# A change to a kernel

A Trainium2 kernel in raw Bass. Each change is traced through the code before it is run; then its result is given, and at the end why.

## The inputs

The reference program's inputs, by name, type and shape:

~~~text
x: float32 [16, 256, 320]
ctx_2048: float32 [16, 256, 512]
fside_S_0: float32 [256]
L0_xattn_Wq: float32 [320, 320]
L0_xattn_Wk: float32 [512, 320]
L0_xattn_Wv: float32 [512, 320]
L0_xattn_Wk_ip: float32 [512, 320]
L0_xattn_Wv_ip: float32 [512, 320]
L0_xattn_Wout: float32 [320, 320]
L0_xattn_bout: float32 [320]
L1_xattn_W_q: float32 [320, 320]
L1_xattn_W_k: float32 [512, 320]
L1_xattn_W_v: float32 [512, 320]
L1_xattn_W_k_ip: float32 [512, 320]
L1_xattn_W_v_ip: float32 [512, 320]
L1_xattn_W_out: float32 [320, 320]
L1_xattn_b_out: float32 [320]
~~~

## The kernel

This version passes the check below. Parts that the changes do not touch are left out, as marked.

~~~python
from contextlib import ExitStack
import concourse.bass as bass
from concourse import mybir
F32 = mybir.dt.float32
F32R = mybir.dt.float32r
I32 = mybir.dt.int32
ALU = mybir.AluOpType
ACT = mybir.ActivationFunctionType
AX = mybir.AxisListType
B, S, C, CD, H, D = 16, 256, 320, 512, 20, 16
T = 256
HG = 4
NGRP = H // HG
SLOT = 32
CK, CC = 112, (0, 112, 208)
TWICE = 3 * CK - C
CO, TWICE_O = (0, 112, 209), 3 * CK - C - 1
MT = [(0, 112), (112, 112), (224, 96)]
OF_GROUP = ((0,), (0, 1), (1,), (1, 2), (2,))
KC = CD // 128
Q_PARTS = (0, 1, 0)
K_PARTS = (0, 0, 1)
KQ, KM = 65, 65
STACKS = 2 * len(Q_PARTS)
LEAD, ROWS = 11, 2
SCALE = float(D) ** -0.5
EPS = 1e-12
ROOT_STEPS, ROOT_SEED = 12, float(0x5f3759df)
NP = 8
S1, G1 = B * H, B * NGRP
T0, T1 = -2 * H, 2 * S1 + 4 * H
NT0, NI0, NV0, TRK0 = 77, T - 77, D + 1, KM + 4
NT, NI, NV, TRK1 = T - 4, 4, D + 6, KM + 2
N2 = NT - 128
NIP = B * NI
NS, NZ = 4, 6
AT0 = dict(q=(-9, -5, -1), k=(-8, -4, 0), spill=(-7, -3, 1), x_in=-22, xts=-14, c_in=-15, cts=-1, tl=2, norm=3, g0=3, tpt=4,
           sem=6, v=(10, 14, 18), xb_in=53, num=44, hst=49, htl=50, om=(64, 67), y=(65, 68), yt=(72, 73), out=69, out_t=74)
AT1 = dict(q=(0, 4, 9), k=(1, 5, 10), spill=(2, 6, 11), x_in=-22, xts=-9, c_in=-15, ctn=-4, cts=-2, v=(6, 8), gr=(12, 13), gl=(13, 14),
           kbd=9, scm=17, vip_in=38, vip=46, cmb=48, rs=((48, 49, 50, 51, 52, 53), (48, 49, 50, 51, 52, 53)), inv=56, f0=60, f2=61, sub=64, tx=65, sum=68, f1=71,
           ptt=72, hst=(74, 76), htl=(75, 77), om=(78, 82), y=(79, 83), out=84, xb_in=66)
NORM, ONCE = -9, -6
ROOTS = tuple(range(2 * H, 2 * H + 32, 4))
FILL0, WV0, WO0 = 4 - H, (-7 - H, -3 - H), -8
WQ_IN, WQ_HI, WQ_LO = S1 - 39, S1 - 35, S1 - 34
WK_IN, WK_HI, WK_LO = S1 - 38, S1 - 33, S1 - 32
WV_IN, WV_HI, WV_LO = S1 - 28, S1 - 24, S1 - 23
WO_IN, WO_HI, WO_LO = S1 + 28, S1 + 32, S1 + 33
MASKS_IN, SMALL, PADS, SEL_IN = S1 - 21, S1 - 19, S1 - 30, S1 - 16
ONES_OF = (S1 - 18, S1 + 2)
def of0(t, off):
    b, r = divmod(t - off, H)
    return b + 1 if r == 0 and 0 <= b + 1 < B else None
def of1(t, off):
    return of0(t - S1, off)
def both(t, off0, off1):
    return [b for b in (of0(t, off0), None if of1(t, off1) is None else B + of1(t, off1)) if b is not None]
def due_group(t, off, lo=0, hi=2 * G1):
    g, r = divmod(t - off, HG)
    return g if r == 0 and lo <= g < hi else None
def stacked(b):
    return 16 * STACKS * b + (16 if b > B else 0)
def mrows(g):
    return 16 * (g // 2 + 1)
class Ring:
    def __init__(self, banks):
        self.banks, self.freed, self.until, self.bank = banks, [None] * len(banks), [T0] * len(banks), {}
    def take(self, key, freed, until, among):
        n = min(range(among), key=lambda i: self.until[i])
        free, self.freed[n], self.until[n] = self.freed[n], freed, until
        self.bank[key] = self.banks[n]
        return self.bank[key], free
def product(e, out, pairs):
    for n, (lhs, rhs) in enumerate(pairs):
        ins = e.matmul(out, lhs, rhs, start=(n == 0), stop=(n == len(pairs) - 1))
    return ins
def product3(e, out, lhs, rhs, cut_l, cut_r, chunks):
    return product(e, out, [(cut_l(lhs[i], c), cut_r(rhs[j], c)) for c in range(chunks) for i, j in ((0, 0), (1, 0), (0, 1))])
def semaphores(nc, ctx, names):
    return {n: ctx.enter_context(nc.semaphore("s_" + n)) for n in names.split()}
def whole(w_dr):
    return w_dr.rearrange("(k p) n -> p k n", p=128)
def build(nc, ctx, a, parts_h, sel_h, rows_h, vall, x1, x1_t, out):
    def tiles(stack):
        def sb(name, shape, dt=F32):
            return stack.enter_context(nc.sbuf_tensor(name, shape, dt))
        def pair(name, shape):
            return sb(name + "H", shape, F32R), sb(name + "L", shape, F32R)
        return sb, pair
    with ExitStack() as raw:
        sb, _ = tiles(raw)
        WQR, WKR, WVR, WOR = ([sb(f"{n}R{i}", [128, k, C]) for i in range(2)] for n, k in (("WQ", 3), ("WK", KC), ("WV", KC), ("WO", 3)))
    sb, pair = tiles(ctx)
    WQ, WK, WV, WO = pair("WQ", [128, 3, C]), pair("WK", [128, KC, C]), pair("WV", [128, KC, C]), pair("WO", [128, 3, C])
    IDENT, MASK, HALF = sb("IDENT", [128, 128]), sb("MASK", [128, 2]), sb("HALF", [128, NIP])
    XT, XTS = sb("XT", [128, 3, S]), pair("XTS", [128, 3, S])
    CT, CTS = sb("CT", [128, KC, T]), pair("CTS", [128, KC, T])
    QKF, PARTS = sb("QKF", [128, 3, 2 * S]), sb("PARTS", [128, 3, 2, 2 * S], F32R)
    QS, KS = sb("QS", [TRK0, H, S], F32R), sb("KS", [TRK0, H, T], F32R)
    MX, MN, NH = sb("MX", [128, 2, 2, 2 * HG]), sb("MN", [128, 2, 2, 4 * HG], F32R), sb("NH", [128, 2, 8 * HG])
    P, PVS = sb("P", [128, NP, 2 * S]), sb("PVS", [128, 2 * S])
    HS, HT, XB = sb("HS", [128, 2, C + 1]), pair("HT", [128, 3, S]), sb("XB", [128, 2, C])
    VB = sb("VB", [128, 2, 2, H, SLOT])
    KIP, RN = sb("KIP", [128, 3, NIP]), sb("RN", [128, 2, NIP])
    ZS = [sb(f"ZS{k}", [128, S]) for k in range(3)]
    with ExitStack() as first:
        sb, pair = tiles(first)
        with ExitStack() as raw:
            WVIR = [raw.enter_context(nc.sbuf_tensor(f"WVIR{i}", [128, KC, C], F32)) for i in range(2)]
        WVI = pair("WVI", [128, KC, C])
        VA, TA, ST = sb("VA", [NT0, 2, H, SLOT]), sb("TA", [128, 2, 2 * S]), sb("ST", [128, 2, 2 * S])
        SN, TMP = sb("SN", [128, 2, 2, NI0]), sb("TMP", [128, 2, 2, NI0])
        G0, TP, TPT, TPM = sb("G0", [NT0, T]), sb("TP", [128, 2, NT0]), sb("TPT", [NT0, S]), sb("TPM", [128, 4, 2])
        ON0 = sb("ON0", [128, 2, 2, 2, H * NV0])
        YT = sb("YT", [128, 3, S])
        R1, IPONE = sb("R1", [128, 2, 2, H]), sb("IPONE", [128, H])
    with ExitStack() as second:
        sb, pair = tiles(second)
        PH, KMASK, KBD = sb("PH", [128, NS, 2 * S], F32R), sb("KMASK", [128, 8, 4]), sb("KBD", [128, 3, 8, 4])
        VMASK, E21 = sb("VMASK", [80, C]), sb("E21", [128, SLOT])
        sb("in_wvi", [128, 32])
        SC, RZ = sb("SC", [128, 3, 2, 80]), sb("RZ", [128, 2, H])
        sb("in_va", [128, 118])
        VIP = sb("VIP", [80, 2, C + 1])
        PM, ZP = sb("PM", [128, 2, 2 * S]), sb("ZP", [128, 2, 2 * S])
        GH, GL = sb("GH", [128, 2, 3, 128], F32R), sb("GL", [128, 2, 3, 128], F32R)
# ... lines 127 to 129 left out
        PT, FM = sb("PT", [80, S]), sb("FM", [128, 3, 2, H])
    ZS += [PVS[:, S:2 * S]]
    def bank(name):
        return ctx.enter_context(nc.psum_tensor(name, [128, 512], F32))
    NAT = [bank(f"NAT{k}") for k in range(2)]
    TR = [bank(f"TR{k}") for k in range(2)]
    PV = bank("PV")
    ring = Ring([bank(f"MISC{k}") for k in range(2)] + [bank("GP")])
    GP = ring.banks[2]
    def take(key, freed, t, slots=None):
        return ring.take(key, freed, t + (slots or (1.3 if t < S1 else 0.8)), 3 if t < S1 - 2 else 2)
    flat = P[:, :, :].rearrange("p r n -> p (r n)")
    ki_raw, vi_raw = (flat[:, n:n + KC * C].rearrange("p (k n) -> p k n", n=C) for n in (0, KC * C))
    CIP, SQ = (flat[:, n:n + KC * NIP].rearrange("p (k n) -> p k n", n=NIP) for n in (2 * KC * C, 2 * KC * C + KC * NIP))
    ONES, VALL = flat[:, 3072:3200], flat[0:NIP, 3200:3200 + C]
# ... lines 145 to 150 left out
    FILLS = 6
    block = ctx.enter_context(nc.Block())
    def of_v(b):
        return 3 * min(b, B) + 2 * max(b - B, 0)
    def heads_of(b):
        return ON1[:, b % 2, :, :].rearrange("p a (h s) -> p a h s", s=NV)
    def tr_free(e, s):
        if s >= 2:
            e.wait_ge(q["sum"] if s - 2 < S1 else q["exp"], s - 1)
    def root_step(e, b, n):
        z, y, w = NRM[:, 0, :, :], NRM[:, 1, :, :], NRM[:, 2, :, :]
# ... lines 162 to 175 left out
        elif n % 3 == 1:
            e.scalar_tensor_tensor(w, w, -0.5, y, ALU.mult, ALU.mult).then_inc(q["nrm"], 1)
        else:
            e.scalar_tensor_tensor(y, w, 1.5, y, ALU.add, ALU.mult).then_inc(q["nrm"], 1)
    def parts_low(e, b, m):
        mn, w = MT[m][1], S + T if b < B else S + NT
        e.tensor_tensor(PARTS[0:mn, m, 1, 0:w], QKF[0:mn, m, 0:w], PARTS[0:mn, m, 0, 0:w].bitcast(F32), ALU.subtract).then_inc(q["qk_lo"], 1)
    @block.tensor
    def _(e):
        for t in range(T0, T1):
            for off, lo, hi, width in ((HG + 4, 0, G1, 4), (HG + 5, G1, 2 * G1, 2)):
                g = due_group(t, off, lo, hi)
                if g is not None:
                    k, free = take(("on", g), (q["on"], g + 1), t, 0.5)
                    e.wait_ge(*free)
                    e.wait_ge(q["pvs"], g + 1)
                    for i in range(width):
                        ins = e.transpose(k[:, i * 128:(i + 1) * 128], PVS[:, i * 128:(i + 1) * 128], IDENT[:, :])
                    ins.then_inc(q["ont"], 1)
            b = of0(t, AT0["hst"])
            if b is not None:
                for i in range(2):
                    k, free = take(("hst", b, i), (q["ht_lo"], 2 * b + i + 1), t, 1.5 + 0.2 * i)
                    e.wait_ge(*free)
                    if i == 0:
                        e.wait_ge(q["hs"], b + 1)
                    for c, c0 in enumerate(CO):
                        ins = e.transpose(k[0:CK, c * 128:(c + 1) * 128], HS[:, i, c0:c0 + CK], IDENT[:, :])
                    ins.then_inc(q["hst"], 1)
            b = of0(t, AT0["sem"])
            if b is not None:
                k, free = take(("sn", b), (q["sn"], b + 1), t, 0.6)
# ... lines 208 to 305 left out
            for m, off in enumerate(AT1["k"]):
                b = of1(t, off)
                if b is not None:
                    (m0, mn), k = MT[m], ring.bank["qk", B + b, m]
                    if m == 0:
                        if b == 0:
                            e.wait_ge(q["w1_lo"], 2)
                        e.wait_ge(q["ct_lo"], B + b + 1)
                    product3(e, k[0:mn, S:S + NT], WK, CTS, lambda w, c: w[:, c, m0:m0 + mn], lambda x, c: x[:, c, 0:NT], KC).then_inc(q["qk"], 1)
            b = of1(t, AT1["ptt"])
            if b is not None:
# ... lines 317 to 321 left out
                ins.then_inc(q["ptt"], 1)
            for i, off in enumerate(AT1["hst"]):
                b = of1(t, off)
                if b is not None:
                    k, free = take(("hst", B + b, i), (q["ht_lo"], 2 * (B + b) + i + 1), t, 1.4)
                    e.wait_ge(*free)
                    if i == 0:
                        e.wait_ge(q["tx"], b + 1)
                        e.wait_ge(q["pt"], b + 1)
                        e.wait_ge(q["vip"], b + 1)
                    for c, c0 in enumerate(CO):
                        e.matmul(k[0:CK, c * 128:(c + 1) * 128], HS[:, i, c0:c0 + CK], IDENT[:, :], start=True, stop=False, is_transpose=True)
                        ins = e.matmul(k[0:CK, c * 128:(c + 1) * 128], VIP[:, b % 2, c0:c0 + CK], PT[:, i * 128:(i + 1) * 128], start=False, stop=True)
                    ins.then_inc(q["hst"], 1)
            for i in range(2):
                for b in both(t, AT0["om"][i], AT1["om"][i]):
                    k, free = take(("om", b, i), (q["y"], 2 * b + i + 1), t, 1.4)
                    e.wait_ge(*free)
                    if i == 0 and b == 0:
                        e.wait_ge(q["w_lo"], 4)
                    if i == 0 and b == B:
                        e.wait_ge(q["w1_lo"], 4)
                    e.wait_ge(q["ht_lo"], 2 * b + i + 1)
                    product3(e, k[:, 0:C], HT, WO, lambda x, c: x[0:CK, c, i * 128:(i + 1) * 128],
                             lambda w, c: w[0:CK, c, :], 3).then_inc(q["om"], 1)
            for i, off in enumerate(AT0["yt"]):
                b = of0(t, off)
                if b is not None:
                    k, free = take(("yt", b, i), (q["yts"], 2 * b + i + 1), t)
                    e.wait_ge(*free)
                    e.wait_ge(q["y"], 2 * b + i + 1)
                    for c, c0 in enumerate(CC):
                        ins = e.transpose(k[0:CK, c * 128:(c + 1) * 128], XB[:, i, c0:c0 + CK], IDENT[:, :])
                    ins.then_inc(q["yt"], 1)
            for m in range(3):
                for b in both(t, AT0["q"][m], AT1["q"][m]):
                    m0, mn = MT[m]
                    k, free = take(("qk", b, m), (q["qk_hi"], 3 * b + m + 1), t, 2.3 if b < B else 1.8)
                    if free:
                        e.wait_ge(*free)
                    if m == 0:
                        if b == 0:
                            e.wait_ge(q["w_lo"], 1)
                        if b == B:
                            e.wait_ge(q["w1_lo"], 1)
                        e.wait_ge(q["xt_lo"], 3 * (b + 1))
                    product3(e, k[0:mn, 0:S], WQ, XTS, lambda w, c: w[0:CK, c, m0:m0 + mn], lambda x, c: x[0:CK, c, :], 3)
            b = of0(t, AT0["tl"])
            if b is not None:
                k, free = take(("tl", b), (q["texp"], b + 1), t, 1.6)
# ... lines 372 to 404 left out
            for n, off in enumerate(AT1["v"]):
                b = of1(t, off)
                if b is not None:
# ... lines 408 to 410 left out
                    if b == 0 and n == 0:
                        e.wait_ge(q["w1_lo"], 3)
                    product3(e, k[0:w_n, 0:C], CTS, WV, lambda x, c: x[:, c, t0:t0 + w_n], lambda y, c: y[:, c, :], KC).then_inc(q["vm"], 1)
            for n, off in enumerate(AT1["gr"]):
# ... lines 415 to 451 left out
    def _(e):
# ... lines 453 to 458 left out
        for t in range(T0, T1):
# ... lines 460 to 468 left out
            if g is not None:
                b, hg = divmod(g - G1, NGRP)
                if g == G1:
                    e.wait_ge(q["hs"], B)
                if b >= 2 and hg == 0:
                    e.wait_ge(q["tx"], b - 1)
                e.wait_ge(q["ont"], g + 1)
                e.copy(heads_of(b)[:, :, HG * hg:HG * hg + HG, :],
                       ring.bank["on", g][:, 0:256].rearrange("p (v h s) -> p v h s", v=2, s=SLOT)[:, :, :, 0:NV]).then_inc(q["on"], 1)
            b = of0(t, AT0["hst"])
            if b is not None:
                for i in range(2):
                    if b:
                        e.wait_ge(q["om"], 2 * (b - 1) + i + 1)
                    e.wait_ge(q["hst"], 2 * b + i + 1)
                    e.copy(HT[0][0:CK, :, i * 128:(i + 1) * 128],
                           ring.bank["hst", b, i][0:CK, 0:384].rearrange("p (c q) -> p c q", c=3)).then_inc(q["ht_hi"], 1)
            b = of0(t, AT0["sem"])
            if b is not None:
                if b >= 2:
# ... lines 489 to 540 left out
            if b is not None:
                if b == 0:
                    e.wait_ge(q["store_t"], 48 * B)
                else:
                    e.wait_ge(q["hst"], 2 * (B + b))
                e.wait_ge(q["ptt"], b + 1)
                e.copy(PT[:, :], ring.bank["ptt", b][0:80, 0:S]).then_inc(q["pt"], 1)
            for i in range(2):
                b = of1(t, AT1["hst"][i])
                if b is not None:
                    b += B
                    if b:
                        e.wait_ge(q["om"], 2 * (b - 1) + i + 1)
                    e.wait_ge(q["hst"], 2 * b + i + 1)
                    e.copy(HT[0][0:CK, :, i * 128:(i + 1) * 128],
                           ring.bank["hst", b, i][0:CK, 0:384].rearrange("p (c q) -> p c q", c=3)).then_inc(q["ht_hi"], 1)
            for i, off in enumerate(AT0["yt"]):
                b = of0(t, off)
                if b is not None:
                    if b and i == 0:
                        e.wait_ge(q["store_t"], 48 * b)
                    e.wait_ge(q["yt"], 2 * b + i + 1)
                    e.copy(YT[0:CK, :, i * 128:(i + 1) * 128],
                           ring.bank["yt", b, i][0:CK, 0:384].rearrange("p (c q) -> p c q", c=3)).then_inc(q["yts"], 1)
            b = of1(t, AT1["scm"])
            if b is not None:
                if b == 0:
# ... lines 568 to 572 left out
            for c in range(3):
                for b in both(t, AT0["xts"] + c, AT1["xts"] + c):
                    if b == 0:
                        continue
# ... lines 577 to 579 left out
                    e.copy(XTS[0][0:CK, c, :], XT[0:CK, c, :]).then_inc(q["xt_hi"], 1)
            b = of0(t, AT0["cts"])
            if b is not None:
                if b:
# ... lines 584 to 603 left out
            if b is not None:
                e.wait_ge(*((q["stm"], b) if b else (q["g0z"], 1)))
                e.wait_ge(q["g0"], b + 1)
                e.mul(G0[:, NT0:T], ring.bank["g0", b][0:NT0, 0:NI0], 0.5).then_inc(q["g0s"], 1)
# ... lines 608 to 611 left out
            for n, off in enumerate(AT0["v"]):
                b = of0(t, off)
                if b is not None:
# ... lines 615 to 622 left out
                    if n == 1:
                        e.mul(dst, src, IPONE[:, 0:1]).then_inc(q["v"], 1)
                    else:
                        e.copy(dst, src).then_inc(q["v"], 1)
# ... lines 627 to 659 left out
            if t == WO0:
                e.wait_ge(q["clear"], 2)
                e.wait_ge(q["w_o"], 64)
                e.copy(WO[0][0:CK, :, :], WOR[1][0:CK, :, :]).then_inc(q["w_hi"], 1)
            if t == ONCE:
                e.wait_ge(q["once"], 1)
# ... lines 666 to 670 left out
            if t == WQ_HI:
                e.wait_ge(q["w1_q"], 48)
                e.wait_ge(q["clear1"], 1)
                e.copy(WQ[0][0:CK, :, :], WQR[1][0:CK, :, :]).then_inc(q["w1_hi"], 1)
            if t == WK_HI:
                e.wait_ge(q["w1_k"], 16)
                e.copy(WK[0][:, :, :], WKR[1][:, :, :]).then_inc(q["w1_hi"], 1)
            if t == WV_HI:
                e.wait_ge(q["w1_v"], 16)
                e.copy(WV[0][:, :, :], WVR[1][:, :, :]).then_inc(q["w1_hi"], 1)
            if t == WO_HI:
                e.wait_ge(q["w1_o"], 64)
                e.wait_ge(q["clear1"], 2)
                e.copy(WO[0][0:CK, :, :], WOR[1][0:CK, :, :]).then_inc(q["w1_hi"], 1)
    @block.vector
    def _(e):
        e.memset(WQR[1][0:TWICE, 2, :], 0.0).then_inc(q["clear"], 1)
        e.memset(WOR[1][0:TWICE_O, 2, :], 0.0).then_inc(q["clear"], 1)
        e.wait_ge(q["w_hi"], 1)
        e.tensor_tensor(WQ[1][0:CK, :, :], WQR[1][0:CK, :, :], WQ[0][0:CK, :, :].bitcast(F32), ALU.subtract).then_inc(q["w_lo"], 1)
        for c in range(3):
            e.wait_ge(q["xt_hi"], c + 1)
            e.tensor_tensor(XTS[1][0:CK, c, :], XT[0:CK, c, :], XTS[0][0:CK, c, :].bitcast(F32), ALU.subtract).then_inc(q["xt_lo"], 1)
        e.memset(G0[:, :], 0.0).then_inc(q["g0z"], 1)
        e.memset(KS[0:KQ, :, :].bitcast(F32), 0.0).then_inc(q["clear"], 1)
        for t in range(T0, T1):
            for m, off in enumerate(AT0["k"]):
                if of0(t, off) == 0:
                    e.wait_ge(q["qk_hi"], m + 1)
                    parts_low(e, 0, m)
            for n, off in enumerate(AT1["gl"]):
                b = of1(t, off)
                if b is not None:
                    k, p = ring.bank["gr", b, n], b % 2
                    if n == 0 and b >= 2:
                        e.wait_ge(q["gp"], H * (b - 1))
                    e.wait_ge(q["gh"], 3 * b + (2, 3)[n])
                    if n == 0:
                        e.tensor_tensor(GL[:, p, 0, :], k[:, 0:128], GH[:, p, 0, :].bitcast(F32), ALU.subtract).then_inc(q["gl"], 1)
                        e.scalar_tensor_tensor(GL[:, p, 1, 0:N2], k[:, 128:NT], 2.0, GH[:, p, 1, 0:N2].bitcast(F32), ALU.mult,
                                               ALU.subtract).then_inc(q["gl"], 1)
                    else:
                        e.tensor_tensor(GL[0:N2, p, 2, 0:N2], k[0:N2, 0:N2], GH[0:N2, p, 2, 0:N2].bitcast(F32), ALU.subtract).then_inc(q["gl"], 1)
            for i in range(2):
                for b in both(t, AT0["htl"], AT1["htl"][i]):
                    if b:
                        e.wait_ge(q["om"], 2 * (b - 1) + i + 1)
                    e.wait_ge(q["ht_hi"], 2 * b + i + 1)
                    e.tensor_tensor(HT[1][0:CK, :, i * 128:(i + 1) * 128],
                                    ring.bank["hst", b, i][0:CK, 0:384].rearrange("p (c q) -> p c q", c=3),
                                    HT[0][0:CK, :, i * 128:(i + 1) * 128].bitcast(F32), ALU.subtract).then_inc(q["ht_lo"], 1)
            for i in range(2):
                for b in both(t, AT0["y"][i], AT1["y"][i]):
                    if i == 0:
                        e.wait_ge(q["xn_in"], 16 * (b + 1))
                    e.wait_ge(q["om"], 2 * b + i + 1)
                    e.tensor_tensor(XB[:, i, :], ring.bank["om", b, i][:, 0:C], XB[:, i, :], ALU.add).then_inc(q["y"], 1)
            s = t + LEAD
            if 0 <= s < 2 * S1:
                b, h = divmod(s, H)
                g, j, k = s // HG, h % HG, s % 2
                v = NAT[k][:, :].rearrange("p (a t) -> p a t", a=2)
# ... lines 733 to 737 left out
                if s < S1:
# ... lines 739 to 744 left out
                    ins.then_inc(q["mx"], 1)
                else:
                    e.tensor_reduce(MX[:, g % 2, 0, 2 * j:2 * j + 2], v[:, :, 0:NT], AX.X, ALU.max).then_inc(q["mx"], 1)
            g = due_group(t, HG - LEAD)
# ... lines 749 to 763 left out
            if g is not None:
                p, n = g % 2, 2 if g < G1 else 1
                top = MX[:, p, 0:n, :].rearrange("p n c -> p (n c)")
                e.wait_ge(q["nh"], 2 * g + 1)
                e.scalar_tensor_tensor(MN[:, p, 1, 0:8 * n], top, -1.0, MN[:, p, 0, 0:8 * n].bitcast(F32), ALU.mult, ALU.subtract).then_inc(q["nh"], 1)
            for n, off in enumerate(AT1["rs"][0]):
                b = of1(t, off)
# ... lines 771 to 773 left out
            if b is not None:
                if b == 0:
                    e.wait_ge(q["hs"], B)
                    e.wait_ge(q["pv"], G1)
                else:
                    e.wait_ge(q["tx"], b)
                e.wait_ge(q["on"], G1 + NGRP * (b + 1))
                e.reciprocal(RZ[:, :, :], heads_of(b)[:, :, :, D]).then_inc(q["cmb"], 1)
            F = [FU[:, k, :, :].rearrange("p a (h n) -> p a h n", n=4) for k in range(5)]
            b = of1(t, AT1["inv"])
            if b is not None:
                e.wait_ge(q["nrm"], ROOT_STEPS * (b + 1))
                e.wait_ge(q["cmb"], 2 * b + 1)
                e.scalar_tensor_tensor(NRM[:, 3, :, :], RZ[:, :, :], 1.0 / EPS, NRM[:, 1, :, :], ALU.mult, ALU.min).then_inc(q["cmb"], 1)
            b = of1(t, AT1["f0"])
            if b is not None:
                e.wait_ge(q["cmb"], 2 * b + 2)
                if b:
                    e.wait_ge(q["ptt"], b)
                e.tensor_tensor(F[0], heads_of(b)[:, :, :, D + 1:D + 5], NRM[:, 3, :, :].unsqueeze(3).broadcast_to([128, 2, H, 4]),
                                ALU.mult).then_inc(q["fu"], 1)
            b = of1(t, AT1["f2"])
            if b is not None:
                if b == 0:
                    e.wait_ge(q["store_t"], 48 * B)
                e.wait_ge(q["sc"], b + 1)
                e.wait_ge(q["fu"], 8 * b + 1)
                e.tensor_tensor(FU[:, 2, :, :], FU[:, 0, :, :], SC[:, b % 3, :, :], ALU.add).then_inc(q["fu"], 1)
                e.wait_ge(q["fu"], 8 * b + 2)
                e.tensor_reduce(FM[:, 0, :, :], F[2], AX.X, ALU.max).then_inc(q["fu"], 1)
            b = of1(t, AT1["sub"])
            if b is not None:
                if b:
                    e.wait_ge(q["fexp"], b)
                e.wait_ge(q["fu"], 8 * b + 3)
                e.tensor_tensor(F[3], F[2], FM[:, 0, :, :].unsqueeze(3).broadcast_to([128, 2, H, 4]), ALU.subtract).then_inc(q["fu"], 1)
            b = of1(t, AT1["sum"])
            if b is not None:
# ... lines 812 to 822 left out
            if b is not None:
                e.wait_ge(q["hst"], 2 * (B + b))
                e.tensor_tensor(HS[:, :, 0:C].rearrange("p a (h d) -> p a h d", d=D), heads_of(b)[:, :, :, 0:D],
                                RZ[:, :, :].unsqueeze(3).broadcast_to([128, 2, H, D]), ALU.mult).then_inc(q["tx"], 1)
# ... lines 827 to 867 left out
            if 0 <= s < S1:
# ... lines 869 to 871 left out
                e.scalar_tensor_tensor(PM[:, s % 2, :], P[:, (S1 + s) % NP, :], 2.0, PH[:, s % NS, :].bitcast(F32), ALU.mult,
                                       ALU.subtract).then_inc(q["pm"], 1)
            b = of0(t, AT0["num"])
            if b is not None:
# ... lines 876 to 878 left out
                for v in range(2):
                    e.reciprocal(R1[:, v, :, :], ON0[:, b % 2, v, :, :].rearrange("p a (h s) -> p a h s", s=NV0)[:, :, :, D]).then_inc(q["rec"], 1)
                e.wait_ge(q["rec"], 4 * b + 2)
                for i in range(2):
                    e.tensor_scalar(R1[:, 1, i, :], R1[:, 1, i, :], MASK[:, i:i + 1], None, ALU.mult).then_inc(q["rec"], 1)
            b = of0(t, AT0["tl"])
            if b is not None:
# ... lines 886 to 899 left out
            if t == FILL0:
                e.wait_ge(q["fill0"], 2)
                e.memset(VA[:, :, :, D:D + 1], 1.0).then_inc(q["fill"], 1)
                e.wait_ge(q["w_rest"], 3 * 16)
                e.tensor_copy(VB[:, :, 0, :, D], IPONE[:, :].unsqueeze(1).broadcast_to([128, 2, H])).then_inc(q["fill"], 1)
                e.memset(VB[:, :, 1, :, D:D + 1], 1.0).then_inc(q["fill"], 1)
                e.memset(HS[:, :, C:C + 1], 1.0).then_inc(q["fill"], 1)
                e.memset(ONES, 1.0).then_inc(q["fill"], 1)
                e.memset(HALF[:, :], 0.5).then_inc(q["fill"], 1)
            if t == WV0[0]:
                e.wait_ge(q["w_hi"], 2)
                e.tensor_tensor(WV[1][:, :, :], WVR[1][:, :, :], WV[0][:, :, :].bitcast(F32), ALU.subtract).then_inc(q["w_lo"], 1)
            if t == WV0[1]:
                e.wait_ge(q["w_hi"], 3)
                e.tensor_tensor(WVI[1][:, :, :], WVIR[1][:, :, :], WVI[0][:, :, :].bitcast(F32), ALU.subtract).then_inc(q["w_lo"], 1)
            if t == WO0:
                e.wait_ge(q["w_hi"], 4)
                e.tensor_tensor(WO[1][0:CK, :, :], WOR[1][0:CK, :, :], WO[0][0:CK, :, :].bitcast(F32), ALU.subtract).then_inc(q["w_lo"], 1)
            if t == NORM:
                e.wait_ge(q["norm"], 1)
# ... lines 920 to 939 left out
    def _(e):
# ... lines 941 to 943 left out
        for t in range(T0, T1):
# ... lines 945 to 961 left out
            if b is not None:
                e.wait_ge(q["rec"], 4 * b + 4)
                for v in range(2):
                    x = ON0[:, b % 2, v, :, :].rearrange("p a (h s) -> p a h s", s=NV0)[:, :, :, 0:D]
                    e.tensor_tensor(x, x, R1[:, v, :, :].unsqueeze(3).broadcast_to([128, 2, H, D]), ALU.mult).then_inc(q["num"], 1)
                o = ON0[:, b % 2, :, :, :].rearrange("p v a (h s) -> p v a h s", s=NV0)
                if b:
                    e.wait_ge(q["hst"], 2 * b)
                e.wait_ge(q["num"], 2 * b + 2)
                e.tensor_tensor(HS[:, :, 0:C].rearrange("p a (h d) -> p a h d", d=D), o[:, 0, :, :, 0:D], o[:, 1, :, :, 0:D],
                                ALU.add).then_inc(q["hs"], 1)
            for c in range(3):
                for b in both(t, AT0["xts"] + c, AT1["xts"] + c):
# ... lines 975 to 978 left out
                    e.wait_ge(q["xt_hi"], 3 * b + c + 1)
                    e.tensor_tensor(XTS[1][0:CK, c, :], XT[0:CK, c, :], XTS[0][0:CK, c, :].bitcast(F32), ALU.subtract).then_inc(q["xt_lo"], 1)
            for b in both(t, AT0["cts"], AT1["cts"]):
                if b > B:
# ... lines 983 to 985 left out
                e.wait_ge(q["ct_hi"], b + 1)
                e.tensor_tensor(CTS[1][:, :, :], CT[:, :, :], CTS[0][:, :, :].bitcast(F32), ALU.subtract).then_inc(q["ct_lo"], 1)
            b = of1(t, AT1["vip"])
            if b is not None:
                e.wait_ge(q["vip_in"], 16 * (b + 1))
                e.tensor_tensor(VIP[:, b % 2, 0:C], VIP[:, b % 2, 0:C], VMASK[:, :], ALU.mult).then_inc(q["vip"], 1)
            if t == NORM:
                e.wait_ge(q["w_cip"], 16)
                e.tensor_tensor(SQ, CIP, CIP, ALU.mult).then_inc(q["once_q"], 1)
            for n, slot in enumerate(ROOTS):
                if t == slot:
                    own = slice(8 * n, 8 * n + 8)
                    e.wait_ge(q["rn"], 1)
                    e.tensor_tensor(RN[:, 1, own], RN[:, 0, own], HALF[:, 0:8], ALU.pow).then_inc(q["once_q"], 1)
            if t == WQ_IN:
                e.wait_ge(q["qk"], 3 * B)
                e.memset(WQR[1][0:TWICE, 2, :], 0.0).then_inc(q["clear1"], 1)
            if t == WO_IN:
                e.wait_ge(q["om"], 2 * B)
                e.memset(WOR[1][0:TWICE_O, 2, :], 0.0).then_inc(q["clear1"], 1)
            if t == WQ_LO:
                e.wait_ge(q["w1_hi"], 1)
                e.tensor_tensor(WQ[1][0:CK, :, :], WQR[1][0:CK, :, :], WQ[0][0:CK, :, :].bitcast(F32), ALU.subtract).then_inc(q["w1_lo"], 1)
            if t == WK_LO:
                e.wait_ge(q["w1_hi"], 2)
                e.tensor_tensor(WK[1][:, :, :], WKR[1][:, :, :], WK[0][:, :, :].bitcast(F32), ALU.subtract).then_inc(q["w1_lo"], 1)
            if t == WV_LO:
                e.wait_ge(q["w1_hi"], 3)
                e.tensor_tensor(WV[1][:, :, :], WVR[1][:, :, :], WV[0][:, :, :].bitcast(F32), ALU.subtract).then_inc(q["w1_lo"], 1)
            if t == WO_LO:
                e.wait_ge(q["w1_hi"], 4)
                e.tensor_tensor(WO[1][0:CK, :, :], WOR[1][0:CK, :, :], WO[0][0:CK, :, :].bitcast(F32), ALU.subtract).then_inc(q["w1_lo"], 1)
            if t == PADS:
                for m in range(3):
                    e.wait_ge(q[f"spilled{m}"], 32 * B)
                e.memset(PARTS[:, :, :, S + NT:S + T].bitcast(F32), 0.0).then_inc(q["pads"], 1)
            if t == SMALL:
                e.wait_ge(q["vm"], 3 * B)
                e.memset(KBD[:, :, :, :], 0.0).then_inc(q["ready"], 1)
                e.memset(E21[:, :], 0.0).then_inc(q["ready"], 1)
                e.wait_ge(q["ready"], 2)
# ... lines 1027 to 1031 left out
    def _(e):
        def load_x(b):
            for c, c0 in enumerate(CC):
                src = a["x_t"][b, c0:c0 + CK, :] if b < B else x1_t[b - B, c0:c0 + CK, :]
                e.dma_start(XT[0:CK, c, :], src).then_inc(q["x_in"], 16)
        def load_ctx(b):
            e.dma_start(CT[:, :, :], a["ctx_t"][b % B].rearrange("(k q) t -> q k t", q=128)).then_inc(q["c_in"], 16)
        def load_rows(dst, w, sem):
            for c, c0 in enumerate(CC):
                e.dma_start(dst[TWICE * (c // 2):CK, c, :], w[c0 + TWICE * (c // 2):c0 + CK, :]).then_inc(sem, 16)
        def load_out(dst, w, bias, sem):
            for c, c0 in enumerate(CC):
                e.dma_start(dst[TWICE_O * (c // 2):CK - c // 2, c, :], w[c0 + TWICE * (c // 2):c0 + CK, :]).then_inc(sem, 16)
            e.dma_start(dst[CK - 1:CK, 2, :], bias).then_inc(sem, 16)
        def spill(b, m):
            m0, mn = MT[m]
            e.wait_ge(q["qk_lo"], 3 * b + m + 1)
            for i in range(2):
                e.dma_start(parts_h[b % 2, i, :, m0:m0 + mn, :].rearrange("j r t -> r j t"),
                            PARTS[0:mn, m, :, i * S:(i + 1) * S].bitcast(F32)).then_inc(q[f"spilled{m}"], 16)
        def stack(b, hg):
            h0, h1 = HG * hg, HG * hg + HG
            for r in range(len(Q_PARTS)):
                for i, dst, parts in ((0, QS, Q_PARTS), (1, KS, K_PARTS)):
                    e.dma_start(dst[16 * r:16 * r + 16, h0:h1, :].bitcast(F32),
                                parts_h[b % 2, i, parts[r], D * h0:D * h1, :].rearrange("(h d) t -> d h t", d=D)).then_inc(q[f"stack{hg}"], 16)
# ... lines 1058 to 1063 left out
        e.dma_start(MASK[:, :], a["mask"]).then_inc(q["w_rest"], 16)
        e.dma_start(IPONE[:, :], a["ip_rows"]).then_inc(q["w_rest"], 16)
        e.dma_start(sel_h[0:4, :], a["sel0"]).then_inc(q["sel_h"], 16)
        e.dma_start(sel_h[4:6, :], a["sel1"]).then_inc(q["sel_h"], 16)
# ... lines 1068 to 1079 left out
        for t in range(T0, T1):
# ... lines 1081 to 1105 left out
            for m in range(3):
                for b in both(t, AT0["spill"][m], AT1["spill"][m]):
                    if b >= 2:
                        for hg in (g for g in range(NGRP) if m in OF_GROUP[g]):
# ... lines 1110 to 1114 left out
            b = of1(t, AT1["vip_in"])
            if b is not None:
                if b < 2:
                    e.wait_ge(q["ready"], 4)
                if b:
                    e.wait_ge(q["vip"], b)
                if b >= 2:
                    e.wait_ge(q["hst"], 2 * (B + b - 1))
                e.dma_start(VIP[:, b % 2, 0:C], vall[NI * b:NI * b + NI, :].unsqueeze(0).broadcast_to([H, NI, C])).then_inc(q["vip_in"], 16)
            b = of0(t, AT0["xb_in"])
            if b is not None:
                if b:
                    e.wait_ge(q["store"], 16 * b)
                    e.wait_ge(q["yt"], 2 * b)
                e.dma_start(XB[:, :, :], a["x"][b].rearrange("(a q) c -> q a c", q=128)).then_inc(q["xn_in"], 16)
            b = of1(t, AT1["xb_in"])
            if b is not None:
                e.wait_ge(q["store"], 16 * (B + b))
                if b == 0:
                    e.wait_ge(q["yt"], 2 * B)
                e.dma_start(XB[:, :, :], x1[b].rearrange("(a q) c -> q a c", q=128)).then_inc(q["xn_in"], 16)
            b = of0(t, AT0["out"])
            if b is not None:
                e.wait_ge(q["y"], 2 * b + 2)
                e.dma_start(x1[b].rearrange("(a q) c -> q a c", q=128), XB[:, :, :]).then_inc(q["store"], 16)
            b = of1(t, AT1["out"])
            if b is not None:
                e.wait_ge(q["y"], 2 * (B + b) + 2)
                e.dma_start(out[b].rearrange("(a q) c -> q a c", q=128), XB[:, :, :]).then_inc(q["store"], 16)
            b = of0(t, AT0["out_t"])
            if b is not None:
                e.wait_ge(q["yts"], 2 * b + 2)
                for c, c0 in enumerate(CC):
                    e.dma_start(x1_t[b, c0 + TWICE * (c // 2):c0 + CK, :], YT[TWICE * (c // 2):CK, c, :]).then_inc(q["store_t"], 16)
            b = of0(t, AT0["x_in"])
            if b is not None and b > 1:
                e.wait_ge(q["xt_lo"], 3 * b)
                load_x(b)
            b = of1(t, AT1["x_in"])
            if b is not None:
                e.wait_ge(q["xt_lo"], 3 * (B + b))
                e.wait_ge(q["store_t"], 48 * min(b + 12, B))
                load_x(B + b)
            b = of0(t, AT0["c_in"])
            if b:
                e.wait_ge(q["ct_lo"], b)
                e.wait_ge(q["g0"], b)
                load_ctx(b)
            b = of1(t, AT1["c_in"])
            if b is not None:
                e.wait_ge(q["ct_lo"], B + b)
# ... lines 1166 to 1180 left out
            if t == WO_IN:
                e.wait_ge(q["om"], 2 * B)
                load_out(WOR[1], a["L1_xattn_W_out"], a["bias1"], q["w1_o"])
        e.wait_ge(q["store"], 32 * B)
        e.wait_ge(q["store_t"], 48 * B)
        for hg in range(NGRP):
            e.wait_ge(q[f"stack{hg}"], stacked(2 * B))
def program(nc, a, out):
    x1 = nc.dram_tensor("x1", (B, S, C), F32, kind="Internal").ap()
    x1_t = nc.dram_tensor("x1_t", (B, C, S), F32, kind="Internal").ap()
    parts = nc.dram_tensor("qk_parts", (2, 2, 2, C, S), F32, kind="Internal").ap()
    sel = nc.dram_tensor("row_sel", (6, T), F32, kind="Internal").ap()
    rows = nc.dram_tensor("max_rows", (2, 32, 128), F32, kind="Internal").ap()
    vall = nc.dram_tensor("v_ip", (B * 4, C), F32, kind="Internal").ap()
    with ExitStack() as ctx:
        build(nc, ctx, a, parts, sel, rows, vall, x1, x1_t, out)
def kernel(**inputs):
# ... lines 1198 to 1221 left out
    for name, v in arr.items():
        arrays[f"in_{name}"] = v
        args[name] = nc.dram_tensor(f"in_{name}", v.shape, mybir.dt.from_np(v.dtype), kind="ExternalInput").ap()
    out = nc.dram_tensor("out_0", (B, S, C), F32, kind="ExternalOutput").ap()
# ... lines 1226 to 1229 left out
~~~

## The check

Each version is built for the chip and then run in the instruction-level simulator with its race detector on. The run must end, and the outputs must be finite and agree with the reference within bounds. A version can fail by a data race, a semaphore race, a deadlock, NaN or inf, wrong values, a read of memory that it has not written, or a refusal by the build. The simulator fills memory that was never written with NaN and refuses most reads of bytes that still belong to an earlier tile.

## Change 1, to the kernel above

~~~diff
--- before.py
+++ after.py
@@ -39,13 +39,16 @@
 AT1 = dict(q=(0, 4, 9), k=(1, 5, 10), spill=(2, 6, 11), x_in=-22, xts=-9, c_in=-15, ctn=-4, cts=-2, v=(6, 8), gr=(12, 13), gl=(13, 14),
            kbd=9, scm=17, vip_in=38, vip=46, cmb=48, rs=((48, 49, 50, 51, 52, 53), (48, 49, 50, 51, 52, 53)), inv=56, f0=60, f2=61, sub=64, tx=65, sum=68, f1=71,
            ptt=72, hst=(74, 76), htl=(75, 77), om=(78, 82), y=(79, 83), out=84, xb_in=66)
+LATE0 = {B - 3: dict(om=(62, 66), y=(63, 67), out=68, yt=(74, 75), out_t=76),
+         B - 2: dict(om=(62, 63), y=(63, 64), out=65, yt=(74, 76), out_t=77),
+         B - 1: dict(hst=54, htl=55, om=(62, 74), y=(63, 75), out=76, yt=(76, 78), out_t=79, xb_in=58)}
 NORM, ONCE = -9, -6
 ROOTS = tuple(range(2 * H, 2 * H + 32, 4))
 FILL0, WV0, WO0 = 4 - H, (-7 - H, -3 - H), -8
 WQ_IN, WQ_HI, WQ_LO = S1 - 39, S1 - 35, S1 - 34
 WK_IN, WK_HI, WK_LO = S1 - 38, S1 - 33, S1 - 32
 WV_IN, WV_HI, WV_LO = S1 - 28, S1 - 24, S1 - 23
-WO_IN, WO_HI, WO_LO = S1 + 28, S1 + 32, S1 + 33
+WO_IN, WO_HI, WO_LO = S1 + 35, S1 + 41, (S1 + 43, S1 + 46, S1 + 49)
 MASKS_IN, SMALL, PADS, SEL_IN = S1 - 21, S1 - 19, S1 - 30, S1 - 16
 ONES_OF = (S1 - 18, S1 + 2)
 def of0(t, off):
@@ -53,8 +56,18 @@
     return b + 1 if r == 0 and 0 <= b + 1 < B else None
 def of1(t, off):
     return of0(t - S1, off)
+def at0(t, name, *at):
+    for b in range(B):
+        off = LATE0.get(b, AT0).get(name, AT0[name])
+        for n in at:
+            off = off[n]
+        if t == off + H * (b - 1):
+            return b
+    return None
 def both(t, off0, off1):
-    return [b for b in (of0(t, off0), None if of1(t, off1) is None else B + of1(t, off1)) if b is not None]
+    return fore(of0(t, off0), of1(t, off1))
+def fore(b0, b1):
+    return [b for b in (b0, None if b1 is None else B + b1) if b is not None]
 def due_group(t, off, lo=0, hi=2 * G1):
     g, r = divmod(t - off, HG)
     return g if r == 0 and lo <= g < hi else None
@@ -112,8 +125,9 @@
         SN, TMP = sb("SN", [128, 2, 2, NI0]), sb("TMP", [128, 2, 2, NI0])
         G0, TP, TPT, TPM = sb("G0", [NT0, T]), sb("TP", [128, 2, NT0]), sb("TPT", [NT0, S]), sb("TPM", [128, 4, 2])
         ON0 = sb("ON0", [128, 2, 2, 2, H * NV0])
+        R1, IPONE = sb("R1", [128, 2, 2, H]), sb("IPONE", [128, H])
+        sb("in_fm", [128, 224])
         YT = sb("YT", [128, 3, S])
-        R1, IPONE = sb("R1", [128, 2, 2, H]), sb("IPONE", [128, H])
     with ExitStack() as second:
         sb, pair = tiles(second)
         PH, KMASK, KBD = sb("PH", [128, NS, 2 * S], F32R), sb("KMASK", [128, 8, 4]), sb("KBD", [128, 3, 8, 4])
@@ -192,7 +206,7 @@
                     for i in range(width):
                         ins = e.transpose(k[:, i * 128:(i + 1) * 128], PVS[:, i * 128:(i + 1) * 128], IDENT[:, :])
                     ins.then_inc(q["ont"], 1)
-            b = of0(t, AT0["hst"])
+            b = at0(t, "hst")
             if b is not None:
                 for i in range(2):
                     k, free = take(("hst", b, i), (q["ht_lo"], 2 * b + i + 1), t, 1.5 + 0.2 * i)
@@ -334,18 +348,18 @@
                         ins = e.matmul(k[0:CK, c * 128:(c + 1) * 128], VIP[:, b % 2, c0:c0 + CK], PT[:, i * 128:(i + 1) * 128], start=False, stop=True)
                     ins.then_inc(q["hst"], 1)
             for i in range(2):
-                for b in both(t, AT0["om"][i], AT1["om"][i]):
+                for b in fore(at0(t, "om", i), of1(t, AT1["om"][i])):
                     k, free = take(("om", b, i), (q["y"], 2 * b + i + 1), t, 1.4)
                     e.wait_ge(*free)
                     if i == 0 and b == 0:
                         e.wait_ge(q["w_lo"], 4)
                     if i == 0 and b == B:
-                        e.wait_ge(q["w1_lo"], 4)
+                        e.wait_ge(q["w1_lo"], 6)
                     e.wait_ge(q["ht_lo"], 2 * b + i + 1)
                     product3(e, k[:, 0:C], HT, WO, lambda x, c: x[0:CK, c, i * 128:(i + 1) * 128],
                              lambda w, c: w[0:CK, c, :], 3).then_inc(q["om"], 1)
-            for i, off in enumerate(AT0["yt"]):
-                b = of0(t, off)
+            for i in range(2):
+                b = at0(t, "yt", i)
                 if b is not None:
                     k, free = take(("yt", b, i), (q["yts"], 2 * b + i + 1), t)
                     e.wait_ge(*free)
@@ -475,7 +489,7 @@
                 e.wait_ge(q["ont"], g + 1)
                 e.copy(heads_of(b)[:, :, HG * hg:HG * hg + HG, :],
                        ring.bank["on", g][:, 0:256].rearrange("p (v h s) -> p v h s", v=2, s=SLOT)[:, :, :, 0:NV]).then_inc(q["on"], 1)
-            b = of0(t, AT0["hst"])
+            b = at0(t, "hst")
             if b is not None:
                 for i in range(2):
                     if b:
@@ -554,8 +568,8 @@
                     e.wait_ge(q["hst"], 2 * b + i + 1)
                     e.copy(HT[0][0:CK, :, i * 128:(i + 1) * 128],
                            ring.bank["hst", b, i][0:CK, 0:384].rearrange("p (c q) -> p c q", c=3)).then_inc(q["ht_hi"], 1)
-            for i, off in enumerate(AT0["yt"]):
-                b = of0(t, off)
+            for i in range(2):
+                b = at0(t, "yt", i)
                 if b is not None:
                     if b and i == 0:
                         e.wait_ge(q["store_t"], 48 * b)
@@ -712,7 +726,7 @@
                     else:
                         e.tensor_tensor(GL[0:N2, p, 2, 0:N2], k[0:N2, 0:N2], GH[0:N2, p, 2, 0:N2].bitcast(F32), ALU.subtract).then_inc(q["gl"], 1)
             for i in range(2):
-                for b in both(t, AT0["htl"], AT1["htl"][i]):
+                for b in fore(at0(t, "htl"), of1(t, AT1["htl"][i])):
                     if b:
                         e.wait_ge(q["om"], 2 * (b - 1) + i + 1)
                     e.wait_ge(q["ht_hi"], 2 * b + i + 1)
@@ -720,7 +734,7 @@
                                     ring.bank["hst", b, i][0:CK, 0:384].rearrange("p (c q) -> p c q", c=3),
                                     HT[0][0:CK, :, i * 128:(i + 1) * 128].bitcast(F32), ALU.subtract).then_inc(q["ht_lo"], 1)
             for i in range(2):
-                for b in both(t, AT0["y"][i], AT1["y"][i]):
+                for b in fore(at0(t, "y", i), of1(t, AT1["y"][i])):
                     if i == 0:
                         e.wait_ge(q["xn_in"], 16 * (b + 1))
                     e.wait_ge(q["om"], 2 * b + i + 1)
@@ -794,8 +808,6 @@
                                 ALU.mult).then_inc(q["fu"], 1)
             b = of1(t, AT1["f2"])
             if b is not None:
-                if b == 0:
-                    e.wait_ge(q["store_t"], 48 * B)
                 e.wait_ge(q["sc"], b + 1)
                 e.wait_ge(q["fu"], 8 * b + 1)
                 e.tensor_tensor(FU[:, 2, :, :], FU[:, 0, :, :], SC[:, b % 3, :, :], ALU.add).then_inc(q["fu"], 1)
@@ -1012,9 +1024,10 @@
             if t == WV_LO:
                 e.wait_ge(q["w1_hi"], 3)
                 e.tensor_tensor(WV[1][:, :, :], WVR[1][:, :, :], WV[0][:, :, :].bitcast(F32), ALU.subtract).then_inc(q["w1_lo"], 1)
-            if t == WO_LO:
-                e.wait_ge(q["w1_hi"], 4)
-                e.tensor_tensor(WO[1][0:CK, :, :], WOR[1][0:CK, :, :], WO[0][0:CK, :, :].bitcast(F32), ALU.subtract).then_inc(q["w1_lo"], 1)
+            for c, slot in enumerate(WO_LO):
+                if t == slot:
+                    e.wait_ge(q["w1_hi"], 4)
+                    e.tensor_tensor(WO[1][0:CK, c, :], WOR[1][0:CK, c, :], WO[0][0:CK, c, :].bitcast(F32), ALU.subtract).then_inc(q["w1_lo"], 1)
             if t == PADS:
                 for m in range(3):
                     e.wait_ge(q[f"spilled{m}"], 32 * B)
@@ -1121,7 +1134,7 @@
                 if b >= 2:
                     e.wait_ge(q["hst"], 2 * (B + b - 1))
                 e.dma_start(VIP[:, b % 2, 0:C], vall[NI * b:NI * b + NI, :].unsqueeze(0).broadcast_to([H, NI, C])).then_inc(q["vip_in"], 16)
-            b = of0(t, AT0["xb_in"])
+            b = at0(t, "xb_in")
             if b is not None:
                 if b:
                     e.wait_ge(q["store"], 16 * b)
@@ -1133,7 +1146,7 @@
                 if b == 0:
                     e.wait_ge(q["yt"], 2 * B)
                 e.dma_start(XB[:, :, :], x1[b].rearrange("(a q) c -> q a c", q=128)).then_inc(q["xn_in"], 16)
-            b = of0(t, AT0["out"])
+            b = at0(t, "out")
             if b is not None:
                 e.wait_ge(q["y"], 2 * b + 2)
                 e.dma_start(x1[b].rearrange("(a q) c -> q a c", q=128), XB[:, :, :]).then_inc(q["store"], 16)
@@ -1141,7 +1154,7 @@
             if b is not None:
                 e.wait_ge(q["y"], 2 * (B + b) + 2)
                 e.dma_start(out[b].rearrange("(a q) c -> q a c", q=128), XB[:, :, :]).then_inc(q["store"], 16)
-            b = of0(t, AT0["out_t"])
+            b = at0(t, "out_t")
             if b is not None:
                 e.wait_ge(q["yts"], 2 * b + 2)
                 for c, c0 in enumerate(CC):
@@ -1153,7 +1166,7 @@
             b = of1(t, AT1["x_in"])
             if b is not None:
                 e.wait_ge(q["xt_lo"], 3 * (B + b))
-                e.wait_ge(q["store_t"], 48 * min(b + 12, B))
+                e.wait_ge(q["store_t"], 48 * min(b + (12 if b < 4 else 11), B))
                 load_x(B + b)
             b = of0(t, AT0["c_in"])
             if b:
~~~

### Trace

1. The diff in order.
 - `LATE0` gives batches 13, 14 and 15 of layer 0 their own slots. `WO_IN/HI/LO` move, and `WO_LO` becomes three slots.
 - `at0` and `fore` are added.
 - SBUF: `R1` and `IPONE` move before `YT`, and a spacer `in_fm` of 224 words is put in front of `YT`.
 - Tensor, scalar, vector and DMA queues use `at0` for hst, htl, om, y, yt, xb_in, out and out_t. These touch the MISC ring banks, HT, XB, YT, x1 and x1_t.
 - The first layer-1 `om` waits for `w1_lo` 6.
 - The vector wait `store_t >= 48 * B` before f2 is removed.
 - The low half of WO is formed per chunk.
 - The layer-1 `x_in` wait uses 12 for b < 4 and 11 after.

2. `of0` gives b at t = off + 20(b-1), and `at0` tests the same equation, so unchanged batches keep their slots (b=0 hst: 49-20 = 29). A plain integer offset with empty `at` is not indexed. Slots:
 - b=12: om 284/287, out 289, yt 292/293, out_t 294.
 - b=13: hst 289, om 302/306, y 303/307, out 308, yt 314/315, out_t 316.
 - b=14: hst 309, xb_in 313, om 322/323, y 323/324, out 325, yt 334/336, out_t 337.
 - b=15: hst 334, htl 335, xb_in 338, om 342/354, y 343/355, out 356, yt 356/358, out_t 359.
 - Layer 1, b=0: hst 374/376, om 378/382, y 379/383, xb_in 366.
 Every stage stays monotone in b, so the counts `2 * b + i + 1` still name the right increment.

3. XB: is it overwritten before its readers finish? `xb_in` waits `store` 16b and `yt` 2b. For b=14 that is store 224 (out at 308) and yt 28 (tensor slot 315). For b=15 it is 240 (325) and yt 30 (336). Layer-1 b=0 at 366 waits 256 (356) and yt 32 (358). Each target is issued by a queue that needs nothing from the DMA queue behind the wait. Closed.

4. HT and HS: the copy for b=15 at 334 waits `om` 29 and 30 (322, 323). Layer-1 b=0 waits `om` 31 and 32 (342, 354). Vector's `tx` at 365 waits `hst` 32, given at 334. Closed.

5. WO: does the reload hit a live reader? At 355 both the memset and `load_out` wait `om >= 32`, reached by slot 354. The scalar copy at 361 waits `w1_o` 64 and `clear1` 2. The low chunks at 363, 366 and 369 wait `w1_hi` 4 and raise `w1_lo` from 3 to 4, 5, 6. The om at 378 waits 6; earlier waits of 1, 2 and 3 are unaffected. The three chunk slices together cover the old operand.

6. `store_t`: each out_t adds 48. Layer-1 x_in sits at 278+20b. b=2 at 318 asks 14 batches (316 is the 14th). b=3 at 338 asks 15 (337). b=4 at 358 would ask 16, issued only at 359 on the same queue, which would hang; the new 11 asks 15. b=5 at 378 asks 16. The counts are total at each wait: at 358 exactly 15 batches were issued, so no later transfer can fill the number. The Trainium skill warns about sharing a DMA semaphore between flights; here each wait asks for everything issued so far. The scalar YT copy of b=15 waits 720, again all issued. Closed.

7. Ring with two banks from t=318 on: can a take wait on itself?
 - At 322 and 323 the two om takes use separate banks. The on take at 324 waits y 29, and the q take at 324 waits y 30, from vector slot 324, ahead of its later work.
 - At 334 hst takes both banks, the second possibly waiting `gl` from vector slot 334, which precedes htl.
 - yt i=0 at 334 then takes the first hst bank (335.5 against 335.7) and waits `ht_lo` 31 from vector slot 335. Vector must first finish slot 334, including the maximum for s=345, fed by tensor.
 - In the passing code, t=329 had on g=80, hst b=15 and q m=2 together, and that q also waited `ht_lo` 31 of slot 330. The q block stands after the yt block with no score between them, so the scores that vector needs are not behind yt either.
 - New is that scalar at 334 waits for this yt. Vector slot 334 would have to need scalar work placed after that copy to close a cycle. Those lines are partly left out and no printed line shows such a need.

8. SBUF layout in words from the common base, by tensor sizes alone.
 - First, by tensor sizes alone: WVI 2560, VA to 3840, TA 4864, ST 5888, SN 6604, TMP 7320, G0 7576, TP 7730, TPT 7986, TPM 7994, ON0 10714. Old YT was 10714 to 11482. Now R1 to 10794, IPONE 10814, spacer 11038, YT 11806.
 - Second: PH with NS=4 to 2048, SC starts at 2560, VIP ends at 3840, PM to 4864, ZP 5888, GH 6656, GL 7424. Then come the left-out lines, and PT and FM.
 - Does YT still lie under FU or FM, which f0 to f1 write from 360 on? The left-out allocations decide the place. The spacer's name and size suggest that f2's write of FM no longer lies on YT; this cannot be proved from the printed lines.

9. R1 and IPONE now sit where YT began. R1's last read is gpsimd at 324, before `hs` 16, and vector's `cmb` at 348 waits `hs` B before any FU or FM write. IPONE's last read is scalar at 294; `cmb` also waits on later scalar `on` increments. PT is written at 372 and still waits `store_t` 768. Closed.

10. Space: weights 8960, IDENT/MASK/HALF 194, X 2304, C 3072, QKF and PARTS 4608, QS/KS 10240, MX/MN/NH 160, P and PVS 4608, HS/HT/XB 2818, VB 2560, KIP/RN 320, ZS 768: 40612. With 11806 this is 52418 words, 209672 bytes, under the about 208 KiB that the Trainium skill's SBUF page gives as usable. It fits by about 3,100 bytes if the left-out lines add nothing outside.

11. Weighing: the printed waits close XB, HT, WO and x1_t. The riskiest new access is the f2 write at 361 without the `store_t` wait, beside the out_t read of YT issued at 359. It rests on YT being moved past what f2 writes by `in_fm`. A race there ranks first among possible faults, then a hang around slot 334. Neither follows from a printed line, and the paired edits (11 for 12, the spacer, `w1_lo` 6) fit together. The forecast is a pass.

Verdict before the run: it passes the check (chance of passing: 73 in 100).

### Result

The version passed the check. It also gave the right result on a Trainium2 chip.

## Why change 1 passed

A near version deadlocked:

~~~text
DeadlockException: Deadlock detected!
simulate(): machine quiescent with 8 timeline(s) still parked — deadlock:
  Core 0: SP waits for an instruction of its own.
  Core 0: SP is stuck at I-32621 (DMACopy, kernel.py:1049): s_store_t (Sem122) is 720 and must be >= 768. SP I-32628 (DMACopy, kernel.py:1161) would add 16, but comes 5 instructions after this wait, on the same engine; 2 more instructions would add to it.
  Core 0: DVE is stuck at I-24707 (TensorTensor, kernel.py:874): s_gp (Sem203) is 42 and must be >= 43. PE I-7650 (Matmult, kernel.py:88) would add 1, but comes 9 instructions after I-7640, where PE is stuck; 277 more instructions would add to it.
[cut]
~~~

From that version to this one:

~~~diff
--- before.py
+++ after.py
@@ -1167,5 +1167,5 @@
             if b is not None:
                 e.wait_ge(q["xt_lo"], 3 * (B + b))
-                e.wait_ge(q["store_t"], 48 * min(b + 12, B))
+                e.wait_ge(q["store_t"], 48 * min(b + (12 if b < 4 else 11), B))
                 load_x(B + b)
             b = of0(t, AT0["c_in"])
~~~

The DMA queue orders this. `LATE0` moves `out_t` of batch 15 to 79 + 280 = slot 359; the old offset 74 gave 354. Layer-1 `x_in` of b=4 sits at 320 - 22 + 60 = slot 358 on the same queue. With `48 * min(b + 12, B)` its wait asks for 768, but only batches 0 to 14 have been issued, which gives 15 × 48 = 720. The three transfers that would add the last 48 come behind the wait.

The near version's message says just this: `s_store_t` is 720 and must be >= 768, and SP would add 16 five instructions later, with 2 more adding to it. The parked DVE and PE lines are likely consequences.

The line `48 * min(b + (12 if b < 4 else 11), B)` asks for 720 at slot 358. b=5 at slot 378 asks for 768, after slot 359. The load stays covered, since it reads `x1_t` of batch 4, stored far earlier. The rule comes from the code and the message: a queue cannot pass a wait whose remaining increments it issues itself later.

The removed `store_t` wait before f2 also held. The move of `YT` behind `in_fm` is likely what keeps f2's write of FM clear of it, though the left-out allocations hide the addresses.

The trace in hindsight. The forecast was right. Step 6 decided it: it named the hang with 12 at b=4 ("would ask 16, issued only at 359 on the same queue") and showed that 11 asks 15. The recounted slots, counts and sums of tensor sizes hold, 52418 words and 209672 bytes included.

Step 8 rested on left-out allocations and on the spacer's name and size. Step 7 rested on partly left-out scalar and vector lines. Step 3's claim about what the queues need, and step 9's gpsimd slot 324, also lean on lines not printed.

The pass settles for the simulator the doubts about the f2 write beside the `YT` read, the cycle at slot 334 and the space. The chip run gave the right result.

To carry over. When a schedule change moves a transfer later on a queue, list every wait on that same queue for its semaphore, and check that each target counts only transfers issued before the wait.
